# A change to a kernel

A Trainium2 kernel in Tile for eight cores. Each change is traced through the code before it is run; then its result is given, and at the end why.

## The inputs

From the reference program:

~~~python
kernel_name = 'mk_adaln_d2_jaxref_r8_912b45'
~~~

The reference program's inputs, by name, type and shape, before any split over the cores:

~~~text
L0_attn_x: bfloat16 [2, 2048, 128]
L0_attn_Wq: bfloat16 [128, 128]
L0_attn_Wk: bfloat16 [128, 128]
L0_attn_Wv: bfloat16 [128, 128]
L0_ffn_w_gate: bfloat16 [352, 128]
L0_ffn_w_up: bfloat16 [352, 128]
L0_ffn_w_down: bfloat16 [128, 352]
L0_c: bfloat16 [2, 128]
L0_wmod: bfloat16 [128, 768]
L1_attn_qk: bfloat16 [128, 128]
L1_attn_ov: bfloat16 [128, 128]
L1_ffn_gate_w: bfloat16 [8, 128]
L1_ffn_lb_bias: bfloat16 [8]
L1_ffn_expert_gate_w: bfloat16 [8, 64, 128]
L1_ffn_expert_up_w: bfloat16 [8, 64, 128]
L1_ffn_expert_down_w: bfloat16 [8, 128, 64]
L1_ffn_shared_gate_w: bfloat16 [128, 128]
L1_ffn_shared_up_w: bfloat16 [128, 128]
L1_ffn_shared_down_w: bfloat16 [128, 128]
L1_c: bfloat16 [2, 128]
L1_wmod: bfloat16 [128, 768]
~~~

## The kernel

This version passes the check below.

~~~python
import numpy as np
import concourse.bass as bass
from concourse import mybir
F32 = mybir.dt.float32
F32R = mybir.dt.float32r
BF = mybir.dt.bfloat16
I32 = mybir.dt.int32
U32 = mybir.dt.uint32
ALU = mybir.AluOpType
ACTF = mybir.ActivationFunctionType
AX = mybir.AxisListType
POS = {4: 0, 0: 1, 1: 2, 2: 3, 3: 4}
NEG = -1.0e30
SCALE = float(1.0 / np.sqrt(np.float32(128.0)))
def input_shard_spec():
    eight = ("core_a", "core_b", "hbm")
    return {
        "L0_ffn_w_gate": (eight, None),
        "L0_ffn_w_up": (eight, None),
    }
def _tables():
    half = 64
    i = np.arange(half, dtype=np.float32)
    theta = np.float32(10000.0) ** (np.float32(-2.0) * i / np.float32(128))
    theta = theta.astype(np.float32)
    tab = np.zeros((8, 128, 514), np.float32)
    for r in range(8):
        pos = (1024 * np.arange(2)[:, None] + 8 * np.arange(128)[None, :] + r).astype(np.float32).reshape(-1)
        ang = (pos[:, None] * theta[None, :]).astype(np.float32)
        c, s = np.cos(ang), np.sin(ang)
        for e in range(128):
            tab[r, e, 0:256] = c[:, e // 2]
            tab[r, e, 256:512] = (-s if e % 2 == 0 else s)[:, e // 2]
        tab[r, :, 512] = -r - 1
        tab[r, :, 513] = -r
    return tab
def _onehot():
    oh = np.zeros((8, 512), np.float32)
    for c in range(4):
        for p in range(128):
            oh[2 * c + p // 64, c * 128 + p] = -NEG
    return oh
def kernel(tc, ins, outs):
    nc = tc.nc
    out = outs[0]
    V, G, A, T, S = nc.vector, nc.gpsimd, nc.scalar, nc.tensor, nc.sync
    x = ins["L0_attn_x"]
    tab_d = nc.inline_tensor(_tables(), name="ropetab")
    oh_d = nc.inline_tensor(_onehot(), name="onehot")
    group = [list(range(8))]
    flat3 = lambda t: t.rearrange("p a d -> p (a d)")
    with tc.sbuf_pool(name="const", bufs=1) as cp:
        def ct(shape, dt, name):
            return cp.tile(shape, dt, name=name)
        xo = ct([128, 4, 128], BF, "xo")
        tab = ct([128, 514], F32, "tab")
        idf = ct([128, 128], F32, "idf")
        idp = ct([128, 2, 128], BF, "idp")
        idb = idp[:, 0, :]
        ones = ct([128, 128], F32, "ones")
        mh = ct([128, 4], F32, "mh")
        onesr = ct([1, 1], BF, "onesr")
        iT = ct([128, 8, 128], BF, "iT")
        iX = ct([1, 128], F32, "iX")
        mT = [ct([128, 8, 128], BF, f"mT{l}") for l in range(2)]
        mX = ct([1, 128], BF, "mX")
        mcol = ct([128, 12], F32, "mcol")
        bcg = ct([128, 2, 2, 128], F32, "bcg")
        bcs_ = ct([128, 2, 2, 128], F32, "bcs")
        bc1 = ct([128, 2, 2, 128], F32, "bc1")
        Ks = [ct([128, 2, 2, 128], BF, f"Ks{s}") for s in range(2)]
        Qs = [ct([128, 2, 2, 128], BF, f"Qs{s}") for s in range(2)]
        Vs = [ct([128, 2, 130], F32R, f"Vs{s}") for s in range(2)]
        Kall = [ct([128, 8, 512], BF, f"Kall{s}") for s in range(2)]
        Vall = [ct([128, 8, 260], F32R, f"Vall{s}") for s in range(2)]
        kx = ct([128, 4], BF, "kx")
        Kx = ct([128, 8, 4], BF, "Kx")
        Vx = ct([1, 8, 260], F32R, "Vx")
        wsend = ct([128, 88], F32R, "wsend")
        wall = ct([128, 8, 88], F32R, "wall")
        hdq = [ct([128, 2, 384], F32, f"hdq{s}") for s in range(2)]
        wd = ct([128, 3, 128], F32R, "wd")
        ew = ct([128, 15, 128], BF, "ew")
        gwT = ct([128, 8], F32, "gwT")
        lb32 = ct([1, 8], F32, "lb32")
        ohb = ct([8, 512], BF, "ohb")
        qko = ct([128, 2, 128], BF, "qko")
        HV = [ct([128, 8, 516], BF, f"HV{s}") for s in range(2)]
        hvs = [ct([128, 516], BF, f"hvs{s}") for s in range(2)]
        wmall = ct([128, 8, 17], F32, "wmall")
        Yall = [ct([128, 8, 128], BF, f"Y{k}") for k in range(4)]
        flag = ct([1, 1], I32, "flag")
        def body(safe, cc, wp, pp):
            sfx = "s" if safe else ""
            deep = "n3 n4 rz".split()
            def wt(shape, dt, name, bufs=None):
                bufs = bufs or (3 if name in deep else None)
                return wp.tile(shape, dt, name=name + sfx, tag=name, **({"bufs": bufs} if bufs else {}))
            def bank(tag, dt=F32):
                w = 512 if dt == F32 else 1024
                sh = [128, 2, w] if tag == "gu" else [128, w]
                return pp.tile(sh, dt, name=tag + sfx, tag=tag, bufs=2)
            semi = iter(cc.sems)
            def bcast(dst, src):
                sem = next(semi)
                inc = cc.remote_dma_broadcast_einops(dst[:], src, remote_sem=sem, repeat="R p f -> S p R f")
                cc.wait_inc(sem, inc, acquire=[dst[:]])
            def lnstats(src, n, nm):
                mv = wt([128, n, 2], F32, f"mv{nm}")
                for k in range(n):
                    st = wt([128, 6], F32, f"st{nm}", bufs=2 * n)
                    V.bn_stats(st[:], src(k))
                    V.bn_aggr(mv[:, k, :], st[:])
                rs = wt([128, n], F32, f"rs{nm}")
                V.tensor_scalar(rs[:], mv[:, :, 1], 1e-5, None, ALU.add)
                G.tensor_tensor(rs[:], rs[:], mh[:, 0:n], ALU.pow)
                return mv, rs
            x1 = x2 = x3 = wt([128, 4, 128], F32, "xr", bufs=1)
            two_k = lambda: wt([128, 512], F32, "t2k", bufs=4)
            zall = wt([128, 8], F32, "zall", bufs=1)
            def quant_steps(src, rows, nb, dst, tag, tail=None, exact=False):
                mk = lambda nm, w, dt=F32: wt([128, w], dt, nm + tag, bufs=1 if exact else None)
                am = mk("qam", nb)
                V.tensor_reduce(am[:rows, :], src, AX.X, ALU.max, apply_absolute_value=True)
                yield
                sc = mk("qsc", nb)
                iv = mk("qiv", nb)
                if not exact:
                    V.tensor_scalar(sc[:rows, :], am[:rows, :], 1.0 / 6.0, 1e-12, ALU.mult, ALU.max)
                    yield
                    V.reciprocal(iv[:rows, :], sc[:rows, :])
                    yield
                else:
                    a, r, s = am[:rows, :], mk("qrr", nb)[:rows, :], sc[:rows, :]
                    V.tensor_scalar(s, a, 1.0 / 6.0, None, ALU.mult)
                    yield
                    for last in (False, True):
                        V.scalar_tensor_tensor(r, s, -4.0, a, ALU.mult, ALU.add)
                        yield
                        V.scalar_tensor_tensor(r, s, -2.0, r, ALU.mult, ALU.add)
                        yield
                        if not last:
                            V.scalar_tensor_tensor(s, r, 1.0 / 6.0, s, ALU.mult, ALU.add)
                            yield
                    V.tensor_scalar(s, s, 1e-12, None, ALU.max)
                    yield
                    V.scalar_tensor_tensor(r, s, float(2.0 ** -22), r, ALU.mult, ALU.is_lt)
                    yield
                    V.tensor_scalar(r, r, float(2.0 ** -20), float(1.0 - 2.0 ** -21), ALU.mult, ALU.add)
                    yield
                    V.reciprocal(iv[:rows, :], s)
                    yield
                    V.tensor_tensor(iv[:rows, :], iv[:rows, :], r, ALU.mult)
                    yield
                v3 = lambda t: t[:rows, :].rearrange("p (n j) -> p n j", j=16)
                bcs = lambda t: t[:rows, :].unsqueeze(2).to_broadcast([rows, nb, 16])
                four = len(dst.shape) == 4
                sp = (lambda v: v.rearrange("p (b n) j -> p b n j", b=2)) if four else (lambda v: v)
                xn = mk("qxn", nb * 16)
                V.tensor_tensor(v3(xn), src, bcs(iv), ALU.mult)
                yield
                c = mk("qc", nb * 16)
                V.tensor_scalar(c[:rows, :].bitcast(U32), xn[:rows, :].bitcast(U32), 0x7F800000, None, ALU.bitwise_and)
                yield
                V.tensor_scalar(c[:rows, :], c[:rows, :], 1.0, float(1.5 * 2 ** 22), ALU.max, ALU.mult)
                yield
                V.tensor_tensor(xn[:rows, :], xn[:rows, :], c[:rows, :], ALU.add)
                yield
                V.tensor_tensor(xn[:rows, :], xn[:rows, :], c[:rows, :], ALU.subtract)
                yield
                (tail or V).tensor_tensor(dst, sp(v3(xn)), sp(bcs(sc)), ALU.mult)
                yield
            def quant(*a, **k):
                for _ in quant_steps(*a, **k):
                    pass
            blk = lambda t: t.rearrange("p (n j) -> p n j", j=16)
            def prep_a(att):
                c01 = wt([4, 128], BF, "c01", bufs=1)
                A.dma_start(out=c01[0:2, :], in_=ins["L0_c"][:, :])
                A.dma_start(out=c01[2:4, :], in_=ins["L1_c"][:, :])
                pid = S.partition_id()
                wqkv = wt([128, 3, 128], BF, "wqkv", bufs=1)
                wmod = [wt([128, 768], BF, f"wmod{i}", bufs=1) for i in range(2)]
                wgu = wt([88, 128], BF, "wgu", bufs=1)
                wdn = wt([128, 352], BF, "wdn", bufs=1)
                egu = wt([128, 10, 128], BF, "egu", bufs=1)
                edn = wt([128, 5, 128], BF, "edn", bufs=1)
                gtw = wt([8, 128], BF, "gtw", bufs=1)
                lbb = wt([1, 8], BF, "lbb", bufs=1)
                oh32 = wt([8, 512], F32, "oh32", bufs=1)
                V.memset(ones[:], 1.0)
                V.memset(idf[:], 1.0)
                V.memset(mh[:], -0.5)
                V.memset(onesr[:], 1.0)
                dum = wt([1, 1], F32, "dum", bufs=1)
                A.activation(dum[:], ones[0:1, 0:1], ACTF.Tanh)
                A.dma_start(out=wqkv[:, 1, :], in_=ins["L0_attn_Wk"][:, :])
                for s in range(2):
                    S.dma_start(out=xo[:, 2 * s:2 * s + 2, :],
                                in_=x[:, 1024 * s:1024 * s + 1024, :].rearrange("b (p r) d -> p b r d", r=8)
                                [:, :, bass.ds(pid, 1), :].rearrange("p b r d -> p b (r d)"))
                    if s == 0:
                        S.dma_start(out=wmod[0][:], in_=ins["L0_wmod"][:, :])
                S.dma_start(out=wqkv[:, 2, :], in_=ins["L0_attn_Wv"][:, :])
                S.dma_start(out=wqkv[:, 0, :], in_=ins["L0_attn_Wq"][:, :])
                S.dma_start(out=tab[:], in_=tab_d[bass.ds(pid, 1)].rearrange("r p f -> p (r f)"))
                S.dma_start(out=wgu[0:44, :], in_=ins["L0_ffn_w_gate"][:, :])
                S.dma_start(out=wgu[44:88, :], in_=ins["L0_ffn_w_up"][:, :])
                S.dma_start(out=wdn[:], in_=ins["L0_ffn_w_down"][:, :])
                S.dma_start(out=wmod[1][:], in_=ins["L1_wmod"][:, :])
                S.dma_start(out=qko[:, 0, :], in_=ins["L1_attn_qk"][:, :])
                S.dma_start(out=qko[:, 1, :], in_=ins["L1_attn_ov"][:, :])
                for o, n, sn in ((0, "L1_ffn_expert_gate_w", "L1_ffn_shared_gate_w"), (5, "L1_ffn_expert_up_w", "L1_ffn_shared_up_w")):
                    S.dma_start(out=egu[:, o:o + 4, :], in_=ins[n][:, :, :].rearrange("(c e) i d -> (e i) c d", c=4))
                    S.dma_start(out=egu[:, o + 4, :], in_=ins[sn][:, :])
                S.dma_start(out=edn[:, 0:4, :].rearrange("h c (e i) -> h (c e) i", i=64),
                            in_=ins["L1_ffn_expert_down_w"][:, :, :].rearrange("e h i -> h e i"))
                S.dma_start(out=edn[:, 4, :], in_=ins["L1_ffn_shared_down_w"][:, :])
                S.dma_start(out=gtw[:], in_=ins["L1_ffn_gate_w"][:, :])
                S.dma_start(out=lbb[:], in_=ins["L1_ffn_lb_bias"][None, :])
                S.dma_start(out=oh32[:], in_=oh_d[:, :])
                G.affine_select(out=idf[:], in_=idf[:], pattern=[[-1, 128]], compare_op=ALU.is_equal, fill=0.0,
                                base=0, channel_multiplier=1)
                for s in range(2):
                    G.memset(Vs[s][:].bitcast(F32), 1.0)
                G.iota(iT[:], pattern=[[-1, 8], [8, 128]], base=0, channel_multiplier=-8, allow_small_or_imprecise_dtypes=True)
                G.iota(iX[:], pattern=[[8, 128]], base=-1024, channel_multiplier=0, allow_small_or_imprecise_dtypes=True)
                G.memset(wsend[:].bitcast(F32), 0.0)
                V.tensor_copy(idp[:, 0, :], idf[:])
                for o in range(2):
                    V.tensor_copy(idp[:, 1, :].rearrange("p (i two) -> p i two", two=2)[:, :, o],
                                  idf[:].rearrange("p (i two) -> p i two", two=2)[:, :, 1 - o])
                pc = bank("av", BF)
                T.transpose(pc[:, 0:4], c01[:], idp[0:4, 0, 0:4])
                cT = wt([128, 4], F32, "cT", bufs=1)
                V.tensor_scalar(cT[:], pc[:, 0:4], 0.5, None, ALU.mult)
                sl = wt([128, 4], F32, "sl", bufs=1)
                A.activation(sl[:], cT[:], ACTF.Tanh)
                n1 = two_k()[:].rearrange("p (k d) -> p k d", k=4)
                hh = wt([128, 4, 128], BF, "hh", bufs=1)
                hl = wt([128, 4, 128], BF, "hl", bufs=1)
                h32 = two_k()[:].rearrange("p (k d) -> p k d", k=4)
                ln = [None] * 2
                ln[0] = lnstats(lambda b: xo[:, b, :], 2, "0")
                V.scalar_tensor_tensor(sl[:], sl[:], 1.0, cT[:], ALU.add, ALU.mult)
                slh = wt([128, 2, 4], BF, "slh", bufs=1)
                V.tensor_copy(slh[:, 0, :], sl[:])
                V.tensor_tensor(slh[:, 1, :], sl[:], slh[:, 0, :], ALU.subtract)
                slb = wt([128, 8, 128], BF, "slb", bufs=1)
                cols = [(0, 0), (0, 1), (1, 0), (1, 1), (1, 3), (1, 4)]
                wT = wt([128, 3, 256], BF, "wT", bufs=1)
                def wtr(i):
                    pw = bank("st")
                    w = 256 if i < 2 else 128
                    T.matmul(pw[:, 0:w], lhsT=wqkv[:, i, :], rhs=flat3(idp[:])[:, 0:w], start=True, stop=True)
                    A.copy(wT[:, i, 0:w], pw[:, 0:w])
                def modcols(ns):
                    pcol = bank("av")
                    for n in ns:
                        l, m = cols[n]
                        for h in range(2):
                            T.matmul(pcol[:, 2 * n:2 * n + 2], lhsT=wmod[l][:, 128 * m:128 * m + 128],
                                     rhs=slh[:, h, 2 * l:2 * l + 2], start=(h == 0), stop=(h == 1))
                    for n in ns:
                        if n % 2:
                            V.tensor_scalar(mcol[:, 2 * n:2 * n + 2], pcol[:, 2 * n:2 * n + 2], 1.0, None, ALU.add)
                        else:
                            V.tensor_copy(mcol[:, 2 * n:2 * n + 2], pcol[:, 2 * n:2 * n + 2])
                wtr(1)
                modcols((0, 1))
                ln[1] = lnstats(lambda b: xo[:, 2 + b, :], 2, "0")
                def norm(s):
                    mv, rs = ln[s]
                    pn = bank("st")
                    for b in range(2):
                        k = 2 * s + b
                        V.tensor_scalar(n1[:, k, :], xo[:, k, :], mv[:, b, 0:1], rs[:, b:b + 1], ALU.subtract, ALU.mult)
                        T.transpose(pn[:, 128 * b:128 * b + 128], n1[:, k, :], idf[:])
                    return pn
                def hpart(s, pn):
                    for b in range(2):
                        k = 2 * s + b
                        p_ = pn[:, 128 * b:128 * b + 128]
                        A.activation(hh[:, k, :], p_, ACTF.Identity, scale=mcol[:, 2 + b:3 + b], bias=mcol[:, b:b + 1])
                        V.tensor_scalar(h32[:, k, :], p_, mcol[:, 2 + b:3 + b], mcol[:, b:b + 1], ALU.mult, ALU.add)
                    V.tensor_tensor(hl[:, 2 * s:2 * s + 2, :], h32[:, 2 * s:2 * s + 2, :], hh[:, 2 * s:2 * s + 2, :], ALU.subtract)
                cs = tab[:, 0:512].rearrange("p (c s d) -> p c s d", c=2, s=2)
                def rot_mm(s, wi):
                    hhs, hls = flat3(hh[:, 2 * s:2 * s + 2, :]), flat3(hl[:, 2 * s:2 * s + 2, :])
                    pk = bank("gu")[:, 0, :]
                    for rhs, first in ((hhs, True), (hls, False)):
                        for o in range(2):
                            T.matmul(pk[:, 256 * o:256 * o + 256], lhsT=wT[:, wi, 128 * o:128 * o + 128], rhs=rhs,
                                     start=(first and o == 0), stop=(not first and o == 1))
                    return pk
                def rot(s, pk, dst, gap=lambda: None):
                    t = two_k()[:].rearrange("p (c b d) -> p c b d", c=2, b=2)
                    V.tensor_tensor(t, pk.rearrange("p (c b d) -> p c b d", c=2, b=2),
                                    cs[:, :, s, :].unsqueeze(2).to_broadcast([128, 2, 2, 128]), ALU.mult)
                    kr = wt([128, 2, 128], F32, "kr")
                    V.tensor_tensor(kr[:], t[:, 0], t[:, 1], ALU.add)
                    A.copy(dst[:, :, 0, :], kr[:])
                    gap()
                    V.tensor_tensor(dst[:, :, 1, :], kr[:], dst[:, :, 0, :], ALU.subtract)
                def v_mm(s):
                    pv = bank("st")
                    for b in range(2):
                        k = 2 * s + b
                        T.matmul(pv[:, 128 * b:128 * b + 128], lhsT=hh[:, k, :], rhs=wT[:, 2, 0:128], start=True, stop=False)
                        T.matmul(pv[:, 128 * b:128 * b + 128], lhsT=hl[:, k, :], rhs=wT[:, 2, 0:128], start=False, stop=True)
                    return pv
                def vpart(s, pv):
                    V.tensor_tensor(Vs[s][:, :, 0:128], pv[:, 0:256].rearrange("p (b d) -> p b d", b=2), bcg[:, :, 0, :], ALU.mult)
                def clampg(dst, src_ps):
                    sg, ab = (two_k()[:].rearrange("p (b m d) -> p b m d", b=2, m=2) for _ in range(2))
                    A.activation(ab, src_ps, ACTF.Abs, scale=2.0)
                    V.tensor_scalar(sg, src_ps, 0.0, 0.5, ALU.is_ge, ALU.subtract)
                    V.scalar_tensor_tensor(dst, ab, 0.5, sg, ALU.max, ALU.mult)
                wguq = wt([88, 128], F32, "wguq", bufs=1)
                wdnq = wt([128, 384], F32, "wdnq", bufs=1)
                qgu = quant_steps(blk(wgu[:]), 88, 8, blk(wguq[:]), "w", exact=True)
                qdn = quant_steps(blk(wdn[:]), 128, 22, blk(wdnq[:, 0:352]), "d", exact=True)
                done_gu = []
                def fill(g, n):
                    for _ in range(n):
                        next(g, None)
                pn0 = norm(0)
                hpart(0, pn0)
                wtr(2)
                wtr(0)
                G.tensor_copy(slb[:], slh[:].rearrange("p a b -> p (a b)").unsqueeze(2).to_broadcast([128, 8, 128]))
                pk0 = rot_mm(0, 1)
                pn1 = norm(1)
                fill(qgu, 2)
                rot(0, pk0, Ks[0], lambda: fill(qgu, 2))
                bcast(Kall[0], Ks[0][:].rearrange("p b a d -> p (b a d)"))
                pb = bank("gu")
                for b in range(2):
                    for h in range(2):
                        T.matmul(pb[:, b, :], lhsT=slb[:, 4 * h + b, :], rhs=wmod[0][:, 256:768], start=(h == 0), stop=(h == 1))
                pb4 = pb[:].rearrange("p b (m d) -> p b m d", m=4)
                pv0 = v_mm(0)
                hpart(1, pn1)
                clampg(bcg[:], pb4[:, :, 0::3, :])
                vpart(0, pv0)
                bcast(Vall[0], flat3(Vs[0][:]))
                pk1 = rot_mm(1, 1)
                rot(1, pk1, Ks[1], lambda: fill(qgu, 2))
                V.tensor_copy(kx[:], Ks[1][:].rearrange("p b a d -> p (b a) d")[:, :, 0])
                bcast(Kx, kx[:])
                bcast(Kall[1], Ks[1][:].rearrange("p b a d -> p (b a d)"))
                pv1 = v_mm(1)
                pq0 = rot_mm(0, 0)
                A.copy(bcs_[:, :, 0, :], pb4[:, :, 1, :])
                A.activation(bcs_[:, :, 1, :], pb4[:, :, 2, :], ACTF.Identity, bias=ones[:, 0:1])
                vpart(1, pv1)
                bcast(Vx, flat3(Vs[1][0:1]))
                bcast(Vall[1], flat3(Vs[1][:]))
                V.tensor_scalar(mT[0][:], iT[:], tab[:, 512:513], NEG, ALU.is_lt, ALU.mult)
                rot(0, pq0, Qs[0], lambda: fill(qgu, 2))
                V.tensor_scalar(mX[:], iX[:], tab[0:1, 512:513], NEG, ALU.is_lt, ALU.mult)
                pq1 = rot_mm(1, 0)
                fill(qdn, 1)
                for _ in range(30):
                    fill(qgu, 1)
                    fill(qdn, 1 if len(done_gu) < 9 else 0)
                    done_gu.append(0)
                att(0, 0, 1)
                pwq = bank("av")
                T.transpose(pwq[:, 0:88], wguq[:], idf[0:88, 0:88])
                rot(1, pq1, Qs[1])
                V.tensor_copy(wsend[:], pwq[:, 0:88])
                bcast(wall, wsend[:])
                fill(qdn, 30)
                G.memset(wdnq[:, 352:384], 0.0)
                for s in range(2):
                    G.memset(hvs[s][:], 1.0)
                    G.memset(hdq[s][:, :, 352:384], 0.0)
                V.tensor_scalar(mT[1][:], iT[:], tab[:, 513:514], NEG, ALU.is_lt, ALU.mult)
                A.copy(lb32[:], lbb[:])
                A.copy(ohb[:], oh32[:])
                return wmod, slb, modcols, clampg, wguq, wdnq, egu, edn, gtw, lbb, oh32
            def prep_b(wmod, slb, modcols, clampg, wguq, wdnq, egu, edn, gtw, lbb, oh32):
                pwq = bank("av")
                for c in range(3):
                    T.transpose(pwq[:, 128 * c:128 * c + 128], wdnq[:, 128 * c:128 * c + 128], idf[:])
                A.copy(wd[:].rearrange("p c d -> p (c d)"), pwq[:, 0:384])
            def prep_c(wmod, slb, modcols, clampg, wguq, wdnq, egu, edn, gtw, lbb, oh32):
                modcols((2, 3, 4, 5))
                pb = bank("gu")
                for b in range(2):
                    for q, m in ((0, 2), (1, 5)):
                        for h in range(2):
                            T.matmul(pb[:, b, 128 * q:128 * q + 128], lhsT=slb[:, 4 * h + 2 + b, :],
                                     rhs=wmod[1][:, 128 * m:128 * m + 128], start=(h == 0), stop=(h == 1))
                clampg(bc1[:], pb[:, :, 0:256].rearrange("p b (m d) -> p b m d", m=2))
                for g0 in range(0, 15, 4):
                    gn = min(4, 15 - g0)
                    pt = bank("av", BF)
                    for j in range(gn):
                        i = g0 + j
                        src = egu[:, i, :] if i < 10 else edn[:, i - 10, :]
                        T.transpose(pt[:, 128 * j:128 * j + 128], src, idb)
                    A.copy(ew[:, g0:g0 + gn, :], pt[:, 0:128 * gn].rearrange("p (a d) -> p a d", a=gn))
                pt = bank("av", BF)
                T.transpose(pt[:, 0:8], gtw[:], idp[0:8, 0, 0:8])
                V.tensor_copy(gwT[:], pt[:, 0:8])
            def attention(l, k, resid, dst):
                s, b = k // 2, k % 2
                if l == 0:
                    Qh, Ql = Qs[s][:, b, 0, :], Qs[s][:, b, 1, :]
                    Kh = lambda g, R: Kall[g][:, R, 256 * b:256 * b + 128]
                    Kl = lambda g, R: Kall[g][:, R, 256 * b + 128:256 * b + 256]
                    Vf = lambda g, R: Vall[g][:, R, 130 * b:130 * b + 130]
                else:
                    Qh = q1[:, k, :]
                    Kh = lambda g, R: HV[g][:, R, 128 * b:128 * b + 128]
                    Vf = lambda g, R: HV[g][:, R, 256 + 130 * b:386 + 130 * b]
                nch = 2 * (s + 1)
                extra = l == 0 and s == 0
                nmb = None
                if safe:
                    mx = wt([128, 8], F32, "mx")
                    for ch in range(nch):
                        g, hf = ch // 2, ch % 2
                        ps = bank("av")
                        for r in range(4):
                            R = 4 * hf + r
                            o = ps[:, 128 * r:128 * r + 128]
                            if g == s:
                                T.matmul(o, lhsT=idb, rhs=mQ[l][:, R, :], start=True, stop=False)
                            T.matmul(o, lhsT=Qh, rhs=Kh(g, R), start=g != s, stop=True)
                        V.tensor_reduce(mx[:, ch:ch + 1], ps[:], AX.X, ALU.max)
                    n = nch
                    if extra:
                        ps = bank("av")
                        T.matmul(ps[:, 0:1], lhsT=idb, rhs=mXc[:], start=True, stop=False)
                        T.matmul(ps[:, 0:1], lhsT=Qh, rhs=Kx[:, 0, 2 * b:2 * b + 1], start=False, stop=True)
                        V.tensor_copy(mx[:, n:n + 1], ps[:, 0:1])
                        n += 1
                    nm = wt([128, 1], F32, "nm")
                    V.tensor_reduce(nm[:], mx[:, 0:n], AX.X, ALU.max, negate=True)
                    nmb = wt([128, 128], BF, "nmb")
                    V.tensor_copy(nmb[:], nm[:].to_broadcast([128, 128]))
                PDT = F32R if l == 0 else BF
                steps = [(ch // 2, ch % 2) for ch in range(nch)]
                if extra:
                    steps.append(None)
                acc = []
                def scores(n):
                    ps = bank("st")
                    if steps[n] is None:
                        o = ps[0:1, 0:128]
                        T.matmul(o, lhsT=onesr[:], rhs=mX[:], start=True, stop=False)
                        if safe:
                            T.matmul(o, lhsT=nmb[:, 0:1], rhs=idb, start=False, stop=False)
                        T.matmul(o, lhsT=Kx[:, 0, 2 * b:2 * b + 1], rhs=Qh, start=False, stop=False)
                        T.matmul(o, lhsT=Kx[:, 0, 2 * b:2 * b + 1], rhs=Ql, start=False, stop=False)
                        T.matmul(o, lhsT=Kx[:, 0, 2 * b + 1:2 * b + 2], rhs=Qh, start=False, stop=True)
                        P = wt([1, 128], PDT, "Px")
                        A.activation(P[:], o, ACTF.Exp, scale=SCALE)
                        return P
                    g, hf = steps[n]
                    if g == s:
                        T.matmul(ps[:], lhsT=idb, rhs=mT[l][:, 4 * hf:4 * hf + 4, :].rearrange("p r d -> p (r d)"),
                                 start=True, stop=False)
                    for r in range(4):
                        R = 4 * hf + r
                        o = ps[:, 128 * r:128 * r + 128]
                        first = g != s
                        last = g != s or r == 3
                        if safe:
                            T.matmul(o, lhsT=nmb[:], rhs=idb, start=first, stop=False)
                            first = False
                        T.matmul(o, lhsT=Kh(g, R), rhs=Qh, start=first, stop=(l == 1 and last))
                        if l == 0:
                            T.matmul(o, lhsT=Kh(g, R), rhs=Ql, start=False, stop=False)
                            T.matmul(o, lhsT=Kl(g, R), rhs=Qh, start=False, stop=last)
                    P = wt([128, 512], PDT, f"P{l}", bufs=3 - l)
                    A.activation(P[:], ps[:], ACTF.Exp, scale=SCALE)
                    return P
                def values(n, P):
                    first_, last_ = n == 0, n == len(steps) - 1
                    if first_:
                        acc.append(bank("av"))
                    av = acc[0]
                    if steps[n] is None:
                        T.matmul(av[:, 0:130], lhsT=P[:], rhs=Vx[:, 0, 130 * b:130 * b + 130], start=first_, stop=last_)
                    else:
                        g, hf = steps[n]
                        for r in range(4):
                            T.matmul(av[:, 0:130], lhsT=P[:, 128 * r:128 * r + 128], rhs=Vf(g, 4 * hf + r),
                                     start=(first_ and r == 0), stop=(last_ and r == 3))
                    if last_:
                        z = zall[:, 4 * l + k:4 * l + k + 1]
                        V.tensor_copy(z, av[:, 128:129])
                        rz = wt([128, 1], F32, "rz")
                        V.reciprocal(rz[:], z)
                        V.scalar_tensor_tensor(dst, av[:, 0:128], rz[:], resid, ALU.mult, ALU.add)
                for n in range(len(steps)):
                    P = scores(n)
                    if pend:
                        pend.pop()()
                    pend.append(lambda n=n, P=P: values(n, P))
                    yield
            def ffn(s):
                mv, rs = lnstats(lambda b: x1[:, 2 * s + b, :], 2, "1")
                h2 = wt([128, 2, 128], F32, "h2")
                for b in range(2):
                    V.scalar_tensor_tensor(h2[:, b, :], x1[:, 2 * s + b, :], mv[:, b, 0:1], bcs_[:, b, 1, :], ALU.subtract, ALU.mult)
                    V.scalar_tensor_tensor(h2[:, b, :], h2[:, b, :], rs[:, b:b + 1], bcs_[:, b, 0, :], ALU.mult, ALU.add)
                hq = wt([128, 2, 128], F32, "hq")
                quant(blk(flat3(h2[:])), 128, 16, blk(flat3(hq[:])), "h")
                yield
                pt = bank("av")
                for b in range(2):
                    T.transpose(pt[:, 128 * b:128 * b + 128], hq[:, b, :], idf[:])
                hqT = wt([128, 2, 128], F32R, "hqT")
                A.copy(flat3(hqT[:]), pt[:, 0:256])
                yield
                pg, pu = bank("gu"), bank("gu")
                tg = wt([128, 2, 352], F32, "tg", bufs=1)
                for b in range(2):
                    T.matmul(pg[:, b, 0:352].rearrange("p (r j) -> p r j", j=44), lhsT=hqT[:, b, :], rhs=wall[:, :, 0:44], start=True, stop=True)
                    A.activation(tg[:, b, :], pg[:, b, 0:352], ACTF.Tanh, scale=0.5)
                for b in range(2):
                    T.matmul(pu[:, b, 0:352].rearrange("p (r j) -> p r j", j=44), lhsT=hqT[:, b, :], rhs=wall[:, :, 44:88], start=True, stop=True)
                hd = wt([128, 2, 352], F32, "hd")
                V.scalar_tensor_tensor(tg[:], tg[:], 1.0, pg[:, :, 0:352], ALU.add, ALU.mult)
                V.scalar_tensor_tensor(hd[:], tg[:], 0.5, pu[:, :, 0:352], ALU.mult, ALU.mult)
                yield
                q4 = hdq[s][:, :, 0:352].rearrange("p b (n j) -> p b n j", j=16)
                quant(blk(flat3(hd[:])), 128, 44, q4, "g", G if s == 0 else V)
                yield
                hdT = wt([128, 2, 3, 128], F32R, "hdT", bufs=1)
                po = bank("av")
                for b in range(2):
                    pt = bank("st")
                    for c in range(3):
                        T.transpose(pt[:, 128 * c:128 * c + 128], hdq[s][:, b, 128 * c:128 * c + 128], idf[:])
                    A.copy(flat3(hdT[:, b]), pt[:, 0:384])
                yield
                for b in range(2):
                    for c in range(3):
                        T.matmul(po[:, 128 * b:128 * b + 128], lhsT=hdT[:, b, c, :], rhs=wd[:, c, :], start=(c == 0), stop=(c == 2))
                tmp = wt([128, 2, 128], F32, "ftmp")
                V.tensor_tensor(tmp[:], po[:, 0:256].rearrange("p (b d) -> p b d", b=2), bcg[:, :, 1, :], ALU.mult)
                V.tensor_tensor(x2[:, 2 * s:2 * s + 2, :], tmp[:], x1[:, 2 * s:2 * s + 2, :], ALU.add)
                yield
            q1 = wt([128, 4, 128], BF, "q1", bufs=1)
            pend = []
            def l1pre(s):
                mv, rs = lnstats(lambda b: x2[:, 2 * s + b, :], 2, "2")
                pt = bank("av")
                for b in range(2):
                    n3 = wt([128, 128], F32, "n3")
                    V.tensor_scalar(n3[:], x2[:, 2 * s + b, :], mv[:, b, 0:1], rs[:, b:b + 1], ALU.subtract, ALU.mult)
                    T.transpose(pt[:, 128 * b:128 * b + 128], n3[:], idf[:])
                for b in range(2):
                    A.activation(hvs[s][:, 128 * b:128 * b + 128], pt[:, 128 * b:128 * b + 128], ACTF.Identity,
                                 scale=mcol[:, 6 + b:7 + b], bias=mcol[:, 4 + b:5 + b])
                pq = bank("st")
                for b in range(2):
                    T.matmul(pq[:, 256 + 128 * b:384 + 128 * b], lhsT=hvs[s][:, 128 * b:128 * b + 128], rhs=qko[:, 1, :], start=True, stop=True)
                T.matmul(pq[:, 0:256], lhsT=qko[:, 0, :], rhs=hvs[s][:, 0:256], start=True, stop=True)
                V.tensor_tensor(hvs[s][:, 256:516].rearrange("p (b d) -> p b d", b=2)[:, :, 0:128],
                                pq[:, 256:512].rearrange("p (b d) -> p b d", b=2), bc1[:, :, 0, :], ALU.mult)
                bcast(HV[s], hvs[s][:])
                A.copy(flat3(q1[:, 2 * s:2 * s + 2, :]), pq[:, 0:256])
            act = wt([128, 5, 512], BF, "act", bufs=1)
            sts = [None] * 2
            def moe(s):
                mv, rs = lnstats(lambda b: x3[:, 2 * s + b, :], 2, "3")
                n4 = wt([128, 2, 128], F32, "n4")
                for b in range(2):
                    V.tensor_scalar(n4[:, b, :], x3[:, 2 * s + b, :], mv[:, b, 0:1], rs[:, b:b + 1], ALU.subtract, ALU.mult)
                yield
                hT32 = wt([128, 2, 128], F32, "hT32")
                hTb = wt([128, 2, 128], BF, "hTb")
                pt = bank("av")
                for b in range(2):
                    T.transpose(pt[:, 128 * b:128 * b + 128], n4[:, b, :], idf[:])
                for b in range(2):
                    sc, bi, p_ = mcol[:, 10 + b:11 + b], mcol[:, 8 + b:9 + b], pt[:, 128 * b:128 * b + 128]
                    A.activation(hT32[:, b, :], p_, ACTF.Identity, scale=sc, bias=bi)
                    V.tensor_scalar(hTb[:, b, :], p_, sc, bi, ALU.mult, ALU.add)
                yield
                plg = bank("av")
                for b in range(2):
                    T.matmul(plg[:, 8 * b:8 * b + 8], lhsT=hT32[:, b, :], rhs=gwT[:], start=True, stop=False)
                    T.matmul(plg[:, 8 * b:8 * b + 8], lhsT=ones[0:1, :], rhs=lb32[:], start=False, stop=True)
                hTf = flat3(hTb[:])
                groups = []
                for cs_ in ((4, 0), (1, 2), (3,)):
                    pgu = bank("gu")[:] if len(cs_) == 2 else bank("st")[:].unsqueeze(1)
                    groups.append((cs_, pgu))
                    for i, c in enumerate(cs_):
                        T.matmul(pgu[:, i, 256:512], lhsT=ew[:, 5 + c, :], rhs=hTf, start=True, stop=True)
                        T.matmul(pgu[:, i, 0:256], lhsT=ew[:, c, :], rhs=hTf, start=True, stop=True)
                sh = [128, 2, 8]
                lg = wt(sh, F32, "lg")
                V.tensor_copy(lg[:], plg[:, 0:16].rearrange("p (k e) -> p k e", e=8))
                m1 = wt([128, 2], F32, "m1")
                V.tensor_reduce(m1[:], lg[:], AX.X, ALU.max)
                eq = wt(sh, F32, "eq")
                bc8 = lambda t: t[:].unsqueeze(2).to_broadcast(sh)
                V.tensor_tensor(eq[:], lg[:], bc8(m1), ALU.is_ge)
                V.scalar_tensor_tensor(eq[:], eq[:], NEG, lg[:], ALU.mult, ALU.add)
                V.tensor_reduce(m1[:], eq[:], AX.X, ALU.max)
                st = wt([128, 2, 16], F32, "stt")
                sts[s] = st
                V.tensor_tensor(st[:, :, 8:16], lg[:], bc8(m1), ALU.is_ge)
                sm1 = wt(sh, BF, "sm1")
                V.tensor_scalar(sm1[:], st[:, :, 8:16], -1.0, None, ALU.add)
                yield
                pst = bank("av", BF)
                for b in range(2):
                    T.transpose(pst[0:8, 128 * b:128 * b + 128], sm1[:, b, :], idb)
                selT = wt([8, 256], BF, "selT")
                A.copy(selT[:], pst[0:8, 0:256])
                ex = wt(sh, F32, "ex")
                A.activation(ex[:], lg[:], ACTF.Exp, scale=-1.0)
                V.tensor_scalar(ex[:], ex[:], 1e37, 1.0, ALU.min, ALU.add)
                V.reciprocal(ex[:], ex[:])
                V.tensor_tensor(ex[:], ex[:], st[:, :, 8:16], ALU.mult)
                den = wt([128, 2], F32, "den")
                V.tensor_reduce(den[:], ex[:], AX.X, ALU.add)
                V.tensor_scalar(den[:], den[:], 1e-8, None, ALU.add)
                V.reciprocal(den[:], den[:])
                V.tensor_tensor(st[:, :, 0:8], ex[:], bc8(den), ALU.mult)
                prods = []
                for cs_, pgu in groups:
                    n = len(cs_)
                    pr = two_k()[:].rearrange("p (i d) -> p i d", i=2)[:, 0:n, :]
                    prods.append(pr)
                    gt = two_k()[:].rearrange("p (i d) -> p i d", i=2)[:, 0:n, :]
                    A.copy(gt, pgu[:, 0:n, 256:512])
                    V.tensor_tensor(pr, pgu[:, 0:n, 0:256], gt, ALU.mult)
                yield
                if s == 1:
                    good = wt([128, 9], F32, "good")
                    V.tensor_scalar(good[:, 0:8], zall[:], 1e20, None, ALU.is_le)
                    V.scalar_tensor_tensor(good[:, 0:8], zall[:], 1e-25, good[:, 0:8], ALU.is_ge, ALU.mult)
                    V.tensor_reduce(good[:, 8:9], good[:, 0:8], AX.X, ALU.add)
                    pws = bank("av")
                    for k in range(4):
                        T.matmul(pws[:, 0:16], lhsT=ones[:], rhs=sts[k // 2][:, k % 2, :], start=(k == 0), stop=(k == 3))
                    T.matmul(pws[:, 16:17], lhsT=ones[:], rhs=good[:, 8:9], start=True, stop=True)
                    wms = wt([128, 17], F32, "wms")
                    V.tensor_copy(wms[:], pws[:, 0:17])
                    bcast(wmall, wms[:])
                for (cs_, pgu), pr in zip(groups, prods):
                    n = len(cs_)
                    for i, c in enumerate(cs_):
                        if c < 4:
                            T.matmul(pgu[:, i, 256:512], lhsT=ohb[:, 128 * c:128 * c + 128], rhs=selT[:], start=True, stop=False)
                            T.matmul(pgu[:, i, 256:512], lhsT=ew[:, c, :], rhs=hTf, start=False, stop=True)
                    tg = two_k()[:].rearrange("p (i d) -> p i d", i=2)[:, 0:n, :]
                    if cs_[0] == 4:
                        A.activation(tg[:, 0], pgu[:, 0, 0:256], ACTF.Tanh, scale=0.5)
                        A.activation(tg[:, 1], pgu[:, 1, 256:512], ACTF.Tanh, scale=0.5)
                    else:
                        A.activation(tg, pgu[:, 0:n, 256:512], ACTF.Tanh, scale=0.5)
                    V.scalar_tensor_tensor(act[:, POS[cs_[0]]:POS[cs_[0]] + n, 256 * s:256 * s + 256], tg, 1.0, pr, ALU.add, ALU.mult)
                yield
            def final():
                dws = wt([128, 5, 128], BF, "dws", bufs=1)
                V.tensor_scalar(dws[:, 4, :], ew[:, 14, :], 0.5, None, ALU.mult)
                wtot = wt([128, 17], F32, "wtot", bufs=1)
                V.tensor_reduce(wtot[:], wmall[:].rearrange("p r c -> p c r"), AX.X, ALU.add)
                if not safe:
                    V.tensor_scalar(flag[:], wtot[0:1, 16:17], 8191.5, None, ALU.is_lt)
                V.tensor_scalar(wtot[:, 8:16], wtot[:, 8:16], 1.0, 2.0, ALU.max, ALU.mult)
                V.reciprocal(wtot[:, 8:16], wtot[:, 8:16])
                V.tensor_tensor(wtot[:, 0:8], wtot[:, 0:8], wtot[:, 8:16], ALU.mult)
                for e in range(8):
                    pr_ = slice(64 * (e % 2), 64 * (e % 2) + 64)
                    if e % 2:
                        A.mul(dws[pr_, e // 2, :], ew[pr_, 10 + e // 2, :], wtot[pr_, e:e + 1])
                    else:
                        V.tensor_scalar(dws[pr_, e // 2, :], ew[pr_, 10 + e // 2, :], wtot[pr_, e:e + 1], None, ALU.mult)
                for s in range(2):
                    po = bank("av")
                    for b in range(2):
                        k = 2 * s + b
                        for j, c in enumerate((4, 0, 1, 2, 3)):
                            T.matmul(po[:, 128 * b:128 * b + 128], lhsT=act[:, POS[c], 128 * k:128 * k + 128], rhs=dws[:, c, :],
                                     start=(j == 0), stop=(j == 4))
                    tmp = wt([128, 2, 128], F32, "otmp")
                    V.tensor_tensor(tmp[:], po[:, 0:256].rearrange("p (b d) -> p b d", b=2), bc1[:, :, 1, :], ALU.mult)
                    ys = wt([128, 2, 128], BF, "ys")
                    V.tensor_tensor(ys[:], tmp[:], x3[:, 2 * s:2 * s + 2, :], ALU.add)
                    for b in range(2):
                        bcast(Yall[2 * s + b], ys[:, b, :])
                        (S if b else A).dma_start(out=out[b].rearrange("(s p r) d -> s p r d", s=2, p=128, r=8)[s],
                                                  in_=Yall[2 * s + b][:])
            mQ, mXc = None, None
            if safe:
                iQ = wt([128, 8, 128], F32, "iQ", bufs=1)
                G.iota(iQ[:], pattern=[[-1, 8], [-8, 128]], base=0, channel_multiplier=8, allow_small_or_imprecise_dtypes=True)
                iXc = wt([128, 1], F32, "iXc", bufs=1)
                G.iota(iXc[:], pattern=[[0, 1]], base=-1024, channel_multiplier=8, allow_small_or_imprecise_dtypes=True)
                mQ = [wt([128, 8, 128], BF, f"mQ{l}", bufs=1) for l in range(2)]
                for l in range(2):
                    V.tensor_scalar(mQ[l][:], iQ[:], tab[:, 512 + l:513 + l], NEG, ALU.is_lt, ALU.mult)
                mXc = wt([128, 1], BF, "mXc", bufs=1)
                V.tensor_scalar(mXc[:], iXc[:], tab[:, 512:513], NEG, ALU.is_lt, ALU.mult)
            ET = mybir.EngineType
            with tc.manual_schedule(engines={ET.PE, ET.Pool}):
                gens = {}
                def att(l, k, n=99):
                    if (l, k) not in gens:
                        src, dst = (xo, x1) if l == 0 else (x2, x3)
                        gens[l, k] = attention(l, k, src[:, k, :], dst[:, k, :])
                    step(gens[l, k], n)
                def step(g, n=1):
                    for _ in range(n):
                        if next(g, 0) == 0:
                            break
                def flush():
                    while pend:
                        pend.pop()()
                f0, f1 = ffn(0), ffn(1)
                if not safe:
                    with tc.manual_schedule(engines={ET.PE, ET.DVE, ET.Activation, ET.Pool}):
                        st_ = prep_a(att)
                att(0, 0)
                att(0, 1)
                att(0, 2, 1)
                step(f0)
                att(0, 2, 3)
                if not safe:
                    prep_b(*st_)
                step(f0)
                att(0, 3, 1)
                step(f0)
                step(f0)
                att(0, 3)
                flush()
                if not safe:
                    prep_c(*st_)
                step(f1)
                step(f0)
                step(f0)
                step(f1)
                step(f1)
                step(f1)
                l1pre(0)
                step(f1, 2)
                l1pre(1)
                m0, m1 = moe(0), moe(1)
                att(1, 0)
                att(1, 1)
                flush()
                step(m0)
                att(1, 2, 2)
                step(m0)
                att(1, 2)
                step(m0)
                att(1, 3)
                flush()
                step(m1)
                step(m0)
                step(m1)
                step(m0)
                step(m1)
                step(m1)
                step(m1)
                final()
        with tc.sbuf_pool(name="work", bufs=2) as wp, tc.psum_pool(name="ps", bufs=1) as pp:
            with tc.collective(replica_groups=group, sems=14,
                               shared_outs=[t[:] for t in [wall, wmall, Kx, Vx] + Kall + Vall + HV + Yall]) as cc:
                body(False, cc, wp, pp)
        redo = nc.values_load(flag[0:1, 0:1], min_val=0, max_val=1)
        with tc.If(redo > 0):
            with tc.sbuf_pool(name="works", bufs=2) as wp, tc.psum_pool(name="pss", bufs=1) as pp:
                with tc.collective(replica_groups=group, sems=7,
                                   shared_outs=[t[:] for t in [wmall] + HV + Yall]) as cc:
                    body(True, cc, wp, pp)
~~~

## The check

Each version is built for the chip and then run in the instruction-level simulator with its race detector on. The run must end, and the outputs must be finite and agree with the reference within bounds. A version can fail by a data race, a semaphore race, a deadlock, NaN or inf, wrong values, a read of memory that it has not written, or a refusal by the build. The simulator fills memory that was never written with NaN and refuses most reads of bytes that still belong to an earlier tile. Tile gives a tile its slot at its first write; tiles of one tag take their slots in the order in which the code first writes them, while other ready work may be reordered; a deadlock over slots is found when the kernel is built.

## Change 1, to the kernel above

~~~diff
--- before.py
+++ after.py
@@ -344,20 +344,19 @@
                 clampg(bcg[:], pb4[:, :, 0::3, :])
                 vpart(0, pv0)
                 bcast(Vall[0], flat3(Vs[0][:]))
+                pq0 = rot_mm(0, 0)
                 pk1 = rot_mm(1, 1)
+                rot(0, pq0, Qs[0], lambda: V.tensor_scalar(mT[0][:], iT[:], tab[:, 512:513], NEG, ALU.is_lt, ALU.mult))
+                A.copy(bcs_[:, :, 0, :], pb4[:, :, 1, :])
+                A.activation(bcs_[:, :, 1, :], pb4[:, :, 2, :], ACTF.Identity, bias=ones[:, 0:1])
+                pv1 = v_mm(1)
                 rot(1, pk1, Ks[1], lambda: fill(qgu, 2))
                 V.tensor_copy(kx[:], Ks[1][:].rearrange("p b a d -> p (b a) d")[:, :, 0])
                 bcast(Kx, kx[:])
                 bcast(Kall[1], Ks[1][:].rearrange("p b a d -> p (b a d)"))
-                pv1 = v_mm(1)
-                pq0 = rot_mm(0, 0)
-                A.copy(bcs_[:, :, 0, :], pb4[:, :, 1, :])
-                A.activation(bcs_[:, :, 1, :], pb4[:, :, 2, :], ACTF.Identity, bias=ones[:, 0:1])
                 vpart(1, pv1)
                 bcast(Vx, flat3(Vs[1][0:1]))
                 bcast(Vall[1], flat3(Vs[1][:]))
-                V.tensor_scalar(mT[0][:], iT[:], tab[:, 512:513], NEG, ALU.is_lt, ALU.mult)
-                rot(0, pq0, Qs[0], lambda: fill(qgu, 2))
                 V.tensor_scalar(mX[:], iX[:], tab[0:1, 512:513], NEG, ALU.is_lt, ALU.mult)
                 pq1 = rot_mm(1, 0)
                 fill(qdn, 1)
@@ -753,9 +752,9 @@
                 att(1, 1)
                 flush()
                 step(m0)
-                att(1, 2, 2)
+                att(1, 2)
                 step(m0)
-                att(1, 2)
+                att(1, 3, 2)
                 step(m0)
                 att(1, 3)
                 flush()
@@ -763,9 +762,7 @@
                 step(m0)
                 step(m1)
                 step(m0)
-                step(m1)
-                step(m1)
-                step(m1)
+                step(m1, 3)
                 final()
         with tc.sbuf_pool(name="work", bufs=2) as wp, tc.psum_pool(name="ps", bufs=1) as pp:
             with tc.collective(replica_groups=group, sems=14,
~~~

### Trace

1. The hunks in order.
 - Hunk 1 (`prep_a`): `rot_mm(0, 0)` moves ahead of `rot_mm(1, 1)`, so the `gu` tiles change order. `rot(0, pq0, ...)`, the `bcs_` reads of `pb4` and `pv1` move up. `mT[0]` becomes the gap of that `rot`, replacing two `qgu` fills. Tags: `gu`, `st`, `t2k`, `kr`.
 - Hunk 2: `att(1, 2)` runs whole, and two steps of `att(1, 3)` come before m0's third step. Tags: `av`, `st`, `P1`.
 - Hunk 3: `step(m1, 3)` replaces three single steps.

2. `gu` has two slots of two banks. First writes are now pk0, pb, pq0, pk1, pq1. pq0 needs pk0's slot, whose last reader is the multiply in `rot(0, pk0, Ks[0], ...)`, earlier on Vector. pk1 needs pq0's slot or pb's, whichever is released first: pq0's only reader is the multiply in `rot(0, pq0, ...)`, pb's last readers are `clampg` and the two `bcs_` reads.

3. Can pk1's wait close a cycle, given that PE, Vector, Scalar and Pool keep code order here? PE: pq0, pk1 (waits), pv1. Scalar: Abs of `clampg`, the copy into `Qs[0]`, the `bcs_` copy, the `bcs_` activation. The `Qs[0]` copy needs `kr`, which needs pq0's matmuls; those precede pk1 on PE. Vector reaches pq0's multiply after `clampg` and `vpart(0, pv0)`, both fed by earlier matmuls. So pq0's multiply and the Scalar `bcs_` reads run without pk1, a slot is released, and PE continues. The first Vector reader of pk1 is `rot(1, pk1, ...)`, after `mT[0]` and the `Qs[0]` residual. No cycle.

4. pq1 takes the slot of pb or of pk1, released by the `bcs_` reads or by the multiply in `rot(1, pk1, ...)`, neither of which needs pq1. For `st` the order is wtr(1), pn0, wtr(2), wtr(0), pn1, pv0, pv1. pv1 needs pn1's slot, freed by `hpart(1, pn1)`, which stands before the moved block.

5. `t2k` has four slots: n1, h32, pk0's t, ab, sg, pq0's t, pk1's t. n1 ends with `norm(1)` and h32 with `hpart(1)`, so sg and pq0's t have slots; pk1's t follows releases from pk0's t and `clampg`. `kr` has two slots, each ended by its own subtract.

6. Are the moved operands written? `rot_mm(0, 0)` reads `wT[:, 0]` from `wtr(0)` and `hh`/`hl` from `hpart(0, pn0)`. `mT[0]` reads `iT`, an early iota, and `tab`, already read by pk0's rotation. `att(0, 0, 1)` reads `mT[0]` and `Qs[0]` afterwards. Every `bcast` keeps its place among broadcasts, so `next(semi)` hands out the same semaphores.

7. Does `qgu` still finish with two fills fewer? With `exact=True` its yields are 1 + 1 + 5 + 5 (max, is_lt, scale, reciprocal, multiply) + 6 = 18. Six come early and the 30-trip loop supplies the remaining 12 before `T.transpose(pwq[:, 0:88], wguq[:], ...)`. `done_gu` still limits qdn to nine trips, and `fill(qdn, 30)` completes it.

8. Hunk 2, `av` with two slots. `att(1, 2)` runs scores 0 to 3 and values 0 to 2; its accumulator holds one slot with values(3) in `pend`. m0's second step takes the other for `pt`, released by `hT32` and `hTb`. `att(1, 3, 2)` issues scores(0), pops values(3) of k=2, whose readers free the accumulator, then scores(1) and values(0) with a new accumulator. m0's third step needs one slot for `plg`, and one is available: two live tiles at most.

9. `st`: group `(3,)` now takes its tile after scores(1) of k=3 and holds it to m0's fifth step. scores(2) and scores(3) share the remaining slot, each freed by its Exp, which waits only for its scores. `P1` has two slots: values(n-2) precedes scores(n) on PE, since `pend` pops one per step.

10. Safe body: the first step of `att(1, 3)` takes four `av` tiles for maxima while k=2's accumulator is held. They cycle through `pt`'s slot, each freed by its `tensor_reduce`; Vector is not in manual order there. `mx` and `nmb` have two slots.

11. Is `x3` complete when read? m0 reads columns 0 and 1 after the `flush()` that follows `att(1, 1)`; m1 starts after the flush following `att(1, 3)`. `step` breaks only on 0, and a yield gives None, so `step(m1, 3)` matches.

12. The riskiest access is pk1's first write, which waits for a `gu` slot. It is closed by pq0's multiply, which stands on Vector behind work that does not need pk1 and frees pq0's slot. No fault was found; a pass is forecast.

Verdict before the run: it passes the check (chance of passing: 90 in 100).

### Result

The version passed the check.

## Why change 1 passed

A near version deadlocked:

~~~text
concourse.bass_interp.DeadlockException: Deadlock detected!
Tile gu_1249 (needed by I-1250, InstMatmult from kernel.py::597) is waiting for a slot of tag 'gu' (without tag= or offset=, a tile's tag is its name) of pool 'ps' (bufs=2); all of that tag's slots are held by gu_1138, gu_1143.
If the tiles on a line above must be live at the same time, raise bufs= for their tag or give some of them another tag.
Core 0, ins I-1251, InstMatmult from kernel.py::598 deadlocked waiting for instruction I-1250, InstMatmult from kernel.py::597 to start in instruction I-1251
[cut]
~~~

From that version to this one:

~~~diff
--- before.py
+++ after.py
@@ -762,8 +762,6 @@
                 step(m0)
                 step(m1)
-                step(m1)
                 step(m0)
-                step(m1)
-                step(m1)
+                step(m1, 3)
                 final()
         with tc.sbuf_pool(name="work", bufs=2) as wp, tc.psum_pool(name="ps", bufs=1) as pp:
~~~

The tail could most easily have broken at tag `gu`, which `bank` gives `bufs=2`. Each `moe` call takes two such tiles in its third step, for the groups `(4, 0)` and `(1, 2)`. It keeps them until its fifth step, where the `ohb` and `ew` matmuls rewrite `pgu` and `A.activation(... ACTF.Tanh ...)` reads it last. While m0 stands between those steps, no `gu` slot is free.

In this version the tail runs `step(m1)`, `step(m0)`, `step(m1)`, `step(m0)`, `step(m1, 3)`. The second `step(m0)` is m0's fifth step, and m1's third comes only inside `step(m1, 3)`. m0's tiles are therefore released first.

The near version has one more `step(m1)` before that `step(m0)`, so m1's third step precedes m0's fifth. `tc.manual_schedule(engines={ET.PE, ET.Pool})` keeps PE in code order. m1's first `pgu` matmul waits for a slot whose release needs PE matmuls behind it. The message names `gu_1249` waiting on `gu_1138` and `gu_1143`; these are likely m1's first tile and m0's two. The rule comes from the message (all slots held) and from the code's order. Grouping the last three m1 steps into one call alters no order by itself.

`prep_a` also holds: pk1's slot is freed by the Vector multiply in `rot(0, pq0, ...)`, which does not depend on pk1.

The trace in hindsight. Steps 2 to 5 and 8 to 10 check the slots in `prep_a` and around `att(1, 3, 2)`, and the pass agrees with them. The recount of `qgu` in step 7 holds: 1 + 1 + 5 + 5 + 6 = 18, six early and 12 in the loop. Step 11 comes nearest to the deciding place: its counts, five single steps for m0 and 1 + 1 + 3 for m1, are right. It asks whether `x3` is complete when read, but does not show that m0's fifth step frees both `gu` tiles before m1's third takes them. Step 9 follows group `(3,)` on `st` to m0's fifth step but leaves out the two `gu` groups beside it. The result settles that this version's slot order does not deadlock when the kernel is built; chip behaviour was not run.

To carry over. When steps of two generators that share a two-slot PSUM tag are reordered under a manual PE order, list for each tile the step that first writes it and the step that last reads it. Where the first generator's tiles hold both slots, check that the last read of one of them precedes the second's first write and, where the second takes two tiles as here, that the last read of the other precedes the first write of its second tile.
